# A change to a kernel

A Trainium2 kernel in raw Bass. Each change is traced through the code before it is run; then its result is given, and at the end why.

## The inputs

From the reference program:

~~~python
kernel_name = 'mk_perceiver_d2_seqx_r2_5f44da'
~~~

The reference program's inputs, by name, type and shape:

~~~text
x: float32 [1, 256, 512]
ctx_1024: float32 [1, 25088, 512]
L0_xattn_W: float32 [512, 1024]
L0_xattn_b: float32 [512]
L0_attn_Wqkv: float32 [1536, 512]
L0_attn_bqkv: float32 [1536]
L0_attn_Wo: float32 [512, 512]
L0_attn_bo: float32 [512]
L0_ffn_gate_w: float32 [16, 512]
L0_ffn_gate_bias: float32 [16]
L0_ffn_w1: float32 [16, 384, 512]
L0_ffn_w2: float32 [16, 512, 384]
L0_ffn_w3: float32 [16, 384, 512]
L0_ffn_ws1: float32 [384, 512]
L0_ffn_ws2: float32 [512, 384]
L0_ffn_ws3: float32 [384, 512]
L1_xattn_Wq: float32 [512, 512]
L1_xattn_bq: float32 [512]
L1_xattn_Wk: float32 [512, 512]
L1_xattn_bk: float32 [512]
L1_xattn_Wv: float32 [512, 512]
L1_xattn_bv: float32 [512]
L1_xattn_Wo: float32 [512, 512]
L1_xattn_bo: float32 [512]
L1_attn_w_qkv: float32 [512, 1536]
L1_attn_b_qkv: float32 [1536]
L1_attn_w_o: float32 [512, 512]
L1_attn_b_o: float32 [512]
L1_ffn_gate_w: float32 [512, 8]
L1_ffn_gate_b: float32 [8]
L1_ffn_w1: float32 [8, 512, 2048]
L1_ffn_b1: float32 [8, 2048]
L1_ffn_w2: float32 [8, 2048, 512]
L1_ffn_b2: float32 [8, 512]
L1_ffn_ln_g: float32 [512]
L1_ffn_ln_b: float32 [512]
~~~

## The kernel

This version passes the check below. Parts that the changes do not touch are left out, as marked.

~~~python
from contextlib import ExitStack
import numpy as np
import concourse.bass as bass
from concourse import mybir
P = 128
F32 = mybir.dt.float32
F32R = mybir.dt.float32r
ALU = mybir.AluOpType
ACT = mybir.ActivationFunctionType
AX = mybir.AxisListType
D = 512
NC = 4
NCTX = 25088
GT = 256
NG = NCTX // GT
NT = NCTX // P
NCH = 4 * NT
NST = (NG - 2) // 3
NPAIR = NG // 2
H = 16
SCALE = float(1.0 / np.sqrt(np.float32(32.0)))
NEG = -1.0e30
C_L0Q, C_L0K, C_L1XQ, C_L1XK, C_L1AQ, C_L1AK = 0, 4, 8, 12, 16, 20
R_L0X, R_L0V, R_L0O, R_XV, R_XO, R_AV, R_AO = range(7)
BSLOT = [0, 1, 2, 3, 0, 1, 2]
NPC = 32
LATE_V = {
    763: [(128, 0)], 765: [(128, 1)], 767: [(128, 2)], 769: [(129, 0), (129, 1)], 771: [(129, 2)],
    773: [(130, 0), (130, 1)], 775: [(130, 2)], 777: [(131, 0), (131, 1)], 779: [(131, 2)],
# ... lines 30 to 37 stand in the diff
d_x d_bc d_wkv d_bi0 d_bi1 d_bi2 d_bi3 d_c0 d_c1 d_c2 d_c3 d_v0 d_v1 d_v2 d_v3 d_v4 d_v5 d_vkept
d_l0x d_wa d_wao d_f0 d_f1 d_g0 d_raw0 d_raw1 d_raw2 d_wx d_wo d_s0 d_s1 d_q d_u0 d_u1 d_wl
d_p0 d_p1 d_p2 d_ln d_b2 d_b1 d_out
dve_seq pool_seq const ln_var ln_rstd ln_xn turned xt_dve xt_act
wkv_hi wv_dve wv_pool wk_pool sums early_hi early_lo early_mm early_out p1_mm x_bias mean_rhs mean_mm x_mean
bq_scaled qk_mm qk_out av_mm av_out x_abias sc_mm sc_max sc_exp sc_rcp scaled turn_mm turn_dve turn_act amix_mm amix_out ao_mm x_attn
f0_xs f0_xs_act f0_hi f0_lo f0_plo f0_up f0_silu f0_mul f0_hhi f0_hlo f0_dn f0_acc gate_mm gate_sig gate_comb
ctx_hi ctx_lo kp_mm k_hi k_lo kr_out kr_hi kr_lo q_mm q_out q_split vp_mm v_out s_mm s_max s_exp s_rcp vs mix_mm ot_dve ot_act xo_mm x_xo x_xbias
f1_xs f1_xs_act f1_hi f1_lo f1_plo f1_up f1_gelu f1_hhi f1_hlo f1_dn f1_acc g1_mm g1_sub g1_exp g1_comb g1_turn g1_pt b2_mm b2_out f1_half x_lnb y_out
""".split()
class Tally:
    def __init__(self, sem):
        self.sem, self.n = sem, 0
    def up(self, by=1):
        self.n += by
        return by
class Waits:
    def __init__(self, e, sems):
        self.e, self.sems, self.passed = e, sems, {}
    def wait_ge(self, name, value):
        if self.passed.get(name, 0) < value:
            self.passed[name] = value
            self.e.wait_ge(self.sems[name], value)
KEPT = range(2 * NST - 15, 2 * NST - 6)
LAST_Q = NST - 1
def ring_place(r):
    return r if r < KEPT.start else r - len(KEPT)
def cs_place(q):
    return 3 if q == LAST_Q else q % 3
def pair_v(n):
    return [2 * q + j for q in range(NST) for j in range(2) if (3 * q + 2) // 2 == n]
def v_tile(n):
    return 6 * (n // 4) + n % 4
def v_count(t):
    return 4 * (t // 6) + t % 6 + 1 if t % 6 < 4 else 0
def due_k(k):
    return (k // 8 + 2, (k % 8) // 2) if k % 2 == 0 and k // 8 + 2 < NG else None
# ... lines 75 to 82 stand in the diff
    return "turn_dve", (16 - len(TURN_ACT)) * u + sum(m not in TURN_ACT for m in range(n + 1))
def lo0(x, m):
    return ("f0_plo", m + 1) if x == 0 and m < 2 else ("f0_lo", 3 * x + m - 1)
def lo1(n, h):
    return ("f1_plo", 2 * h + 2) if n == 0 else ("f1_lo", 4 * (n - 1) + 2 * h + 2)
def build(nc, a):
    ctx = ExitStack()
    with ctx:
        def sb(name, shape, dt=F32, over=None):
            return (over or ctx).enter_context(nc.sbuf_tensor(name, shape, dt))
        X = sb("X", [P, 2, D])
        XT = sb("XT", [P, NC, 256])
        BI = sb("BI", [P, 4, D])
        BC = sb("BC", [P, 24])
        ident = sb("ident", [P, P])
        mask0 = sb("mask0", [P, 384])
        mask1 = sb("mask1", [P, 256])
        lt = sb("lt", [P, 256])
        st = sb("st", [P, 2, 6])
        mv = sb("mv", [P, 2, 2])
        rstd = sb("rstd", [P, 2])
        half = sb("half", [P, 2])
        bq = sb("bq", [P, 2, NC])
        small = sb("small", [P, 1024])
        PB = ctx.enter_context(nc.psum_tensor("PB", [P, 8, 512], F32))
        vscr = nc.dram_tensor("v_scr", (2 * NST, P, D), F32, kind="Internal").ap()
        def bank(b, o=0, n=512):
            return PB[:, b, o:o + n]
        kv_life, ffn_life, life = ExitStack(), ExitStack(), ExitStack()
        WKV = sb("WKV", [P, 4, NC, D], F32R, kv_life)
        RAW = sb("RAW", [P, 3, NC * GT], over=kv_life)
        WF = sb("WF", [P, 2, 3, 1536], over=ffn_life)
        W0 = sb("W0", [P, 4096], over=life)
        AR = sb("AR", [P, 12288], over=life)
        early = ExitStack()
        CS = sb("CS", [P, 4, 2, NC, GT], F32R, early)
        early.close()
        WA = sb("WA", [P, 8192], over=life)
        life.close()
        life = ExitStack()
        WS = sb("WS", [P, 2, 3, 2, 1536], F32R, life)
        XS = sb("XS", [P, 2, NC, 256], F32R, life)
        HS = sb("HS", [P, 2, 3, 2, 256], F32R, life)
        HF = sb("HF", [P, 2, 3, 256], over=life)
# ... lines 127 to 132 stand in the diff
        QS = sb("QS", [P, 4, NC, 256], F32R, life)
# ... lines 134 to 145 stand in the diff
        RW = sb("RW", [P, 3, 4096], over=ctx)
        WSA = sb("WSA", [P, 2, 2, 2048], F32R)
        AL = sb("AL", [P, 12288], over=life)
        life.close()
        WSB = sb("WSB", [P, 2, 2, 2048], F32R)
        XS1 = sb("XS1", [P, 2, NC, 256], F32R)
        HS1 = sb("HS1", [P, 4, 2, 256], F32R)
        HF1 = sb("HF1", [P, 4, 256])
        LN = sb("LN", [P, 2, D])
        MS = sb("MS", [P, 1024])
        ACC = sb("ACC", [P, 2, D])
        XNM = sb("XNM", [P, 2, D])
        S = {name: ctx.enter_context(nc.semaphore(name)) for name in SEMAPHORES}
        wraw = WF[:, 0].rearrange("p m f -> p (m f)")[:, 0:2048]
        VR = RAW[:, :, :].rearrange("p r f -> p (r f)").rearrange("p (r n) -> p r n", r=6)
        VKEPT = WF[:, 1].rearrange("p m f -> p (m f)").rearrange("p (r n) -> p r n", r=len(KEPT))
        def v_place(r):
            return VKEPT[:, r - KEPT.start] if r in KEPT else VR[:, ring_place(r) % 6]
        sums = small[:, 0:4 * NG]
        csum = small[:, 400:404]
        w0 = W0[:, :].rearrange("p (m c n) -> p m c n", m=2, c=NC)
        SBC = AR[:, 10240:10752].rearrange("p (c i) -> p c i", c=NC)
        class Attention:
            def __init__(self, u, W, A, PT, cq, ck, rv, ro, d_w, mask, blocks, roll):
                NB = len(blocks)
                self.u, self.cq, self.ck, self.rv, self.ro, self.d_w = u, cq, ck, rv, ro, d_w
                self.mask, self.blocks, self.roll, self.NB, self.W = mask, blocks, roll, NB, 128 * NB
                w = self.W
                self.XN = A[:, 9216:10240].rearrange("p (i n) -> p i n", i=2)
                self.QT = A[:, 0:1024].rearrange("p (c i) -> p c i", c=NC)
                self.KT = A[:, 1024:2048].rearrange("p (c i) -> p c i", c=NC)
                self.V = A[:, 2048:3072].rearrange("p (i n) -> p i n", i=2)
                self.SM = A[:, 3072:3072 + 16 * w].rearrange("p (b s w) -> p b s w", b=4, s=4)
                self.PT = [z.rearrange("p (s w) -> p s w", s=4) for z in PT]
                self.ATT = A[:, 11264:12288].rearrange("p (c i) -> p c i", c=NC)
                self.wq = W[:, 0:6144].rearrange("p (c n) -> p c n", c=NC)
                self.wo = W[:, 6144:8192].rearrange("p (c n) -> p c n", c=NC)
                self.rng = {i: [z for z, (q, _) in enumerate(blocks) if q == i] for i in range(2)}
        nm_a = small[:, 0:32].rearrange("p (b s i) -> p b s i", b=4, i=2)
        su_a = small[:, 32:64].rearrange("p (h i) -> p h i", i=2)
        rc_a = small[:, 64:96].rearrange("p (h i) -> p h i", i=2)
        WL = RW[:, 1:3, :].rearrange("p r f -> p (r f)")
# ... lines 188 to 194 left out
        XNX = EE[:, 2].rearrange("p s i -> p (s i)").rearrange("p (i n) -> p i n", i=2)
# ... lines 196 to 200 left out
        wqx = EE[:, 0:2].rearrange("p b s i -> p (b s i)").rearrange("p (c n) -> p c n", c=NC)
        qf = EE[:, 3].rearrange("p c i -> p (c i)")
        nm, su, rc = (small[:, o:o + 4 * RING].rearrange("p (b s) -> p b s", b=RING) for o in (0, 32, 64))
        KBANK = ((6, 2, 3, 7), (6, 2, 3, 4))
        VBANK = {1: 7}
        def k_done(g, part):
            return (("k_hi", "k_lo")[part], 4 * g + 4) if g < 2 else (("kr_hi", "kr_lo")[part], 4 * (g - 2) + 4)
# ... lines 208 to 216 left out
        def stack_q(e, s, quarters):
            for q in quarters:
                e.dma_start(
                    QS[32 * q:32 * q + 32, s, :, :].bitcast(F32),
                    QHL[32 * s:32 * s + 32, q // 2, :, :].bitcast(F32)).then_inc(S["d_q"], 16)
        def sync_program(e):
            w = Waits(e, S)
            def load_bias(r):
                s = BSLOT[r]
                e.dma_start(BI[:, s, :], a["brow"][r:r + 1, :].to_broadcast([P, D])).then_inc(S[f"d_bi{s}"], 16)
# ... lines 227 to 280 left out
            e.dma_start(small[:, 0:80], a["l0g"]).then_inc(S["d_g0"], 16)
            def load_ctx(g):
                if g >= 3:
                    w.wait_ge("ctx_lo", g - 2)
                e.dma_start(RAW[:, g % 3, :], a["ctx"][g]).then_inc(S[f"d_raw{g % 3}"], 16)
            for b in range(6):
                w.wait_ge(f"d_v{b}", 16 * len(range(b, ring_place(2 * NST), 6)))
            for g in range(3):
                load_ctx(g)
            for x in range(2, 17):
                load0(x)
            w.wait_ge("f0_acc", 34)
            e.dma_start(wqx, a["l1x"][:, 0:2048].rearrange("p (c n) -> p c n", c=NC)).then_inc(S["d_wx"], 16)
            def stack_k(g):
                if g >= 2:
                    w.wait_ge("s_mm", 16 * (g - 2) + 16)
                for part in range(2):
                    w.wait_ge(*k_done(g, part))
                    for s in range(4):
                        for q in (part, part + 2):
                            e.dma_start(
                                STK[32 * q:32 * q + 32, g % 2, s, :, :].bitcast(F32),
                                KHL[32 * s:32 * s + 32, g % 2, part, :, :].bitcast(F32)).then_inc(S[f"d_s{g % 2}"], 16)
            def fetch_v(t):
                if t >= 4:
                    w.wait_ge("vs", 4 * (t - 4) + 4)
                r = 2 * (t // 6) + t % 2
                e.dma_start(V[:, t % 4, :], vscr[r]).then_inc(S[f"d_u{t % 2}"], 16)
            load_ctx(3)
            stack_k(0)
            load_ctx(4)
            w.wait_ge("q_split", 1)
            for s in range(3):
                stack_q(e, s, range(4))
            stack_k(1)
            load_ctx(5)
            for k in range(NCH):
                t, c = k // 4, k % 4
                g = t // 2
                if k % 8 == 7 and g + 2 < NG:
                    stack_k(g + 2)
                if c == 0 and (t + 2) % 6 in (4, 5) and t + 2 < NT:
# ... lines 323 to 335 stand in the diff
            w.wait_ge("av_mm", 4)
            load_piece(1)
            e.dma_start(LN[:, :, :], a["lngb"].unsqueeze(0).to_broadcast([P, 2, D])).then_inc(S["d_ln"], 16)
            e.dma_start(b2, a["b2"]).then_inc(S["d_b2"], 16)
            e.dma_start(MS[:, 512:680], a["l1g"]).then_inc(S["d_b1"], 16)
            w.wait_ge("ao_mm", 4)
            load_piece(2)
            for n in range(3, NPC):
                load_piece(n)
            for i in range(2):
                w.wait_ge("y_out", i + 1)
                e.dma_start(a["out"][:, i, :], X[:, i, :]).then_inc(S["d_out"], 16)
            w.wait_ge("d_out", 32)
        def tensor_program(e):
            w = Waits(e, S)
            def idle_products(n, b):
                for _ in range(n):
                    e.matmul(bank(b, 0, 128), ident[:, :], ident[:, :], start=True, stop=True)
            def turn_x(u, b=0, idle=(0, 0)):
                w.wait_ge("const", 1)
                for i in range(2):
                    idle_products(idle[i], 5)
                    w.wait_ge("ln_xn", 2 * u + i + 1)
                    for c in range(NC):
                        m = e.transpose(bank(b + c // 2, 256 * (c % 2) + 128 * i, 128),
                                        xns[u][:, i, 128 * c:128 * c + 128], ident[:, :])
                        if i and c % 2:
                            m.then_inc(S["turned"], 1)
            def wait_xt(u):
                if u != 2 and u != 5:
                    w.wait_ge("xt_dve", (1, 2, 0, 3, 5)[u])
                w.wait_ge("xt_act", (1, 2, 4, 5, 7, 9)[u])
            def early_v(r, parts):
                q, j = r // 2, 128 * (r % 2)
                w.wait_ge("early_hi", q + 1)
                if r >= 3:
                    w.wait_ge("early_out", r - 2)
                for z in parts:
                    xh, wh = PASSES[z]
                    if wh:
                        w.wait_ge("wv_dve", 3)
                        w.wait_ge("wv_pool", 1)
                    if xh:
                        w.wait_ge("early_lo", q + 1)
                    for c in range(NC):
                        w.wait_ge("wkv_hi", c + 1)
                        m = e.matmul(bank(5 + r % 3), CS[:, cs_place(q), xh, c, j:j + 128], WKV[:, 2 + wh, c, :],
# ... lines 383 to 404 left out
            def attention(A):
# ... lines 406 to 413 left out
                def project(c, qk):
                    z = 2 * c + qk
                    if z >= 2:
                        w.wait_ge("qk_out", 8 * u + z - 1)
                    elif u == 0:
                        w.wait_ge("early_out", 2 * LAST_Q + 1)
                    o = 512 * qk + 128 * c
                    for k in range(NC):
                        m = e.matmul(bank(6 + qk, 0, 256), A.wq[:, k, o:o + 128], XT[:, k, :],
                                     start=(k == 0), stop=(k == NC - 1))
                    m.then_inc(S["qk_mm"], 1)
# ... lines 425 to 430 left out
                def scores(c):
                    w.wait_ge("qk_out", 8 * u + 2 * c + 2)
                    if c:
                        w.wait_ge("sc_max", 3 * (4 * u + c - 1) + 1)
                    for i in range(2):
                        z0, nz = A.rng[i][0], len(A.rng[i])
                        j0 = A.blocks[z0][1]
                        for s in range(4):
                            r = slice(32 * s, 32 * s + 32)
                            m = e.matmul(bank(s, 128 * z0, 128 * nz), A.QT[r, c, 128 * i:128 * i + 128],
                                         A.KT[r, c, 128 * j0:128 * (j0 + nz)], start=True, stop=True)
                    m.then_inc(S["sc_mm"], 1)
# ... lines 443 to 454 left out
                def mix(c):
                    for s in range(4):
                        w.wait_ge(*turned_by(u, 4 * c + s))
                    w.wait_ge("av_out", 2 * u + 2)
                    if c >= 2:
                        w.wait_ge("amix_out", 4 * u + c - 1)
                    for z, (i, j) in enumerate(A.blocks):
                        for s in range(4):
                            h = 4 * c + s
                            m = e.matmul(
                                PB[32 * s:32 * s + 32, 6 + c % 2, 128 * i:128 * i + 128],
                                A.V[:, j, 32 * h:32 * h + 32], A.PT[c % 2][:, s, 128 * z:128 * z + 128],
                                start=(z == A.rng[i][0]), stop=(z == A.rng[i][-1]), skip_group_check=True)
                    m.then_inc(S["amix_mm"], 1)
# ... lines 469 to 477 left out
                project(0, 0)
                project(0, 1)
                project(1, 0)
                scores(0)
                for c in range(1, NC):
                    project(c, 1)
                    if c + 1 < NC:
                        project(c + 1, 0)
                    else:
                        values(0)
                    scores(c)
# ... lines 489 to 492 left out
                mix(0)
                mix(1)
# ... lines 495 to 497 left out
                mix(2)
                project_out(1, 0)
                mix(3)
# ... lines 501 to 508 left out
            def up0(x, k):
                r, n = x % 2, 3 * x + k
                if n >= 3:
                    w.wait_ge("f0_mul", n - 2)
                for u in range(2):
                    w.wait_ge("f0_hi", 3 * x + u + 1)
                    w.wait_ge("f0_xs", 1)
                    w.wait_ge("f0_xs_act", 1)
                    for z, (wh, xh) in enumerate(UP_PASSES):
                        if wh:
                            w.wait_ge(*lo0(x, u))
                        if xh:
                            w.wait_ge("f0_xs", 3)
                        wt = WS[:, r, u, wh, :].rearrange("p (c n) -> p c n", c=NC)
                        for c in range(NC):
                            m = e.matmul(bank(k, 256 * u, 256), wt[:, c, 128 * k:128 * k + 128], XS[:, xh, c, :],
                                         start=(z == 0 and c == 0), stop=(z == 2 and c == 3))
                m.then_inc(S["f0_up"], 1)
            def down0(x, i):
                r = x % 2
                w.wait_ge(*lo0(x, 2))
                if x >= 2:
                    w.wait_ge("f0_acc", 2 * (x - 2) + i + 1)
                for k in range(3):
                    w.wait_ge("f0_hlo", 3 * x + k + 1)
                    for z, (hh, wh) in enumerate(PASSES):
                        wt = WS[:, r, 2, wh, :].rearrange("p (k n) -> p k n", k=3)
                        m = e.matmul(bank(4 + 2 * r + i), HS[:, r, k, hh, 128 * i:128 * i + 128], wt[:, k, :],
                                     start=(k == 0 and z == 0), stop=(k == 2 and z == 2))
                m.then_inc(S["f0_dn"], 1)
            for k in range(3):
                up0(0, k)
            wait_xt(2)
            w.wait_ge("d_g0", 16)
            for i in range(2):
                for c in range(NC):
                    m = e.matmul(bank(3, 16 * i, 16), XT[:, c, 128 * i:128 * i + 128], gw0[:, c, :],
                                 start=(c == 0), stop=(c == NC - 1))
            m.then_inc(S["gate_mm"], 1)
            for x in range(1, 17):
                for k in range(3):
                    up0(x, k)
                    if k:
# ... lines 552 to 564 stand in the diff
                if part == 0:
                    w.wait_ge("ctx_lo", g + 1)
                    if n == 1:
                        w.wait_ge("k_lo", 4)
                    elif n:
                        w.wait_ge("v_out", n)
                xh, wh = PASSES[part]
                for c in range(NC):
                    m = e.matmul(bank(VBANK.get(n, 5)), CTX[:, g % 3, xh, c, j:j + 128], WKV[:, 2 + wh, c, :],
                                 start=(part == 0 and c == 0), stop=(part == 2 and c == 3))
                if part == 2:
                    m.then_inc(S["vp_mm"], 1)
            def scores(k, half):
                t, c = k // 4, k % 4
                g, j = t // 2, 128 * (t % 2)
                w.wait_ge(f"d_s{g % 2}", 256 * (g // 2 + 1))
                if k >= 2:
                    w.wait_ge("s_exp", 2 * (k - 2) + half + 1)
                for s in (2 * half, 2 * half + 1):
                    m = e.matmul(bank(2 * (k % 2) + half, 256 * (s % 2), 256), STK[:, g % 2, s, c, j:j + 128],
                                 QS[:, s, c, :], start=True, stop=True)
                m.then_inc(S["s_mm"], 1)
            def mix(k):
                t, c, b = k // 4, k % 4, k % RING
                w.wait_ge("vs", k + 1)
                for s in range(4):
                    m = e.matmul(
                        PB[32 * s:32 * s + 32, 6 + c // 2, 256 * (c % 2):256 * (c % 2) + 256],
                        VS[:, b, 32 * s:32 * s + 32], EE[:, b, s, :],
                        start=(t == 0 and c % 2 == 0), stop=(t == NT - 1), skip_group_check=True)
                m.then_inc(S["mix_mm"], 1)
            for ch, kb in enumerate(KBANK[0]):
                project_k(0, ch, kb)
            turn_x(3)
            wait_xt(3)
            w.wait_ge("d_wx", 16)
            for c4 in range(NC):
                for c in range(NC):
                    m = e.matmul(bank(2 + c4, 0, 256), wqx[:, c, 128 * c4:128 * c4 + 128], XT[:, c, :],
                                 start=(c == 0), stop=(c == NC - 1))
                m.then_inc(S["q_mm"], 1)
            for ch, kb in enumerate(KBANK[1]):
                w.wait_ge("q_out", ch)
                project_k(1, ch, kb)
            w.wait_ge("q_split", 1)
            for n in range(2):
# ... lines 611 to 633 stand in the diff
                for c in range(2):
                    e.matmul(bank(2 + i), OT[:, c, 128 * i:128 * i + 128], WO[:, c, :], start=(c == 0), stop=False)
            w.wait_ge("ot_act", 1)
            for i in range(2):
                for c in range(2, NC):
                    m = e.matmul(bank(2 + i), OT[:, c, 128 * i:128 * i + 128], WO[:, c, :],
                                 start=False, stop=(c == NC - 1))
                m.then_inc(S["xo_mm"], 1)
            attention(attn[1])
            turn_x(5, 6, (0, 10))
            idle_products(2, 5)
            def up1(n):
                pc, f = n // 4, n % 4
                w.wait_ge("f1_hi", 4 * pc + 2)
                w.wait_ge("f1_xs", 1)
                w.wait_ge("f1_xs_act", 1)
                if n >= 4:
                    w.wait_ge("f1_gelu", n - 3)
                for z, (wh, xh) in enumerate(UP_PASSES):
                    if wh:
                        w.wait_ge(*lo1(pc, 0))
                    if xh:
                        w.wait_ge("f1_xs", 3)
                    w1 = WS1[pc % 2][:, 0, wh, :].rearrange("p (c n) -> p c n", c=NC)
                    for c in range(NC):
                        m = e.matmul(bank(n % 4, 0, 256), w1[:, c, 128 * f:128 * f + 128], XS1[:, xh, c, :],
                                     start=(z == 0 and c == 0), stop=(z == 2 and c == 3))
                m.then_inc(S["f1_up"], 1)
            def down1(n, i):
                pc, f = n // 4, n % 4
                x, fc = n // 16, n % 16
                w.wait_ge("f1_hlo", n + 1)
                w.wait_ge(*lo1(pc, 1))
                if fc == 0 and x == 1:
                    w.wait_ge("b2_out", 2)
                if fc == 0 and x >= 2:
                    w.wait_ge("f1_acc", 2 * (x - 2) + i + 1)
                for z, (hh, wh) in enumerate(PASSES):
                    w2 = WS1[pc % 2][:, 1, wh, :].rearrange("p (f n) -> p f n", f=4)
                    m = e.matmul(bank(4 + 2 * (x % 2) + i), HS1[:, n % 4, hh, 128 * i:128 * i + 128], w2[:, f, :],
                                 start=(fc == 0 and z == 0), stop=(fc == 15 and z == 2))
                if i:
                    m.then_inc(S["f1_dn"], 1)
                elif n == 127:
# ... lines 678 to 704 left out
        def scalar_program(e):
# ... lines 706 to 816 left out
            def k_hi(g, ch, kb=4):
                w.wait_ge("kp_mm", 4 * g + ch + 1)
                e.activation(KHL[:, g % 2, 0, ch, :], bank(kb, 0, GT), ACT.Identity,
                             bias=BC[:, C_L1XK + ch:C_L1XK + ch + 1]).then_inc(S["k_hi"], 1)
            def exps(k, half):
                b = k % RING
                w.wait_ge("s_max", 2 * k + half + 1)
                if k >= RING:
                    w.wait_ge("mix_mm", k - RING + 1)
                for s in (2 * half, 2 * half + 1):
                    m = e.activation(EE[:, b, s, :], bank(2 * (k % 2) + half, 256 * (s % 2), 256), ACT.Exp,
                                     bias=nm[:, b, s:s + 1], accum_out=su[:, b, s:s + 1])
                m.then_inc(S["s_exp"], 1)
            for ch, kb in enumerate(KBANK[0]):
                k_hi(0, ch, kb)
            move_xt(3)
            for ch, kb in enumerate(KBANK[1]):
                k_hi(1, ch, kb)
                if ch:
                    w.wait_ge("q_split", 1)
                    stack_q(e, 3, ((0,), (1,), (2, 3))[ch - 1])
            for k in range(NCH):
                exps(k, 0)
                exps(k, 1)
            w.wait_ge("mix_mm", NCH)
            e.activation(OT[:, 2:4, :].rearrange("p c i -> p (c i)"), bank(7), ACT.Copy).then_inc(S["ot_act"], 1)
# ... lines 843 to 872 left out
        def vector_program(e):
# ... lines 874 to 900 left out
            for n in range(NPAIR):
                w.wait_ge(f"d_c{n % 4}", 16 * (n // 4 + 1))
                e.tensor_reduce(
                    sums[:, 8 * n:8 * n + 8], AR[:, 2048 * (n % 4):2048 * (n % 4) + 2048].rearrange("p (g f) -> p g f", f=GT),
# ... lines 905 to 1126 left out
            def split_hi(g, parts=range(2)):
                w.wait_ge(f"d_raw{g % 3}", 16 * (g // 3 + 1))
                if g >= 3:
                    w.wait_ge("kp_mm", 4 * (g - 3) + 4)
# ... lines 1131 to 1135 left out
            def split_lo(g):
                w.wait_ge("ctx_hi", 2 * g + 2)
                e.tensor_tensor(CTX[:, g % 3, 1, :, :].rearrange("p c j -> p (c j)"), RAW[:, g % 3, :],
                                CTX[:, g % 3, 0, :, :].rearrange("p c j -> p (c j)").bitcast(F32),
                                ALU.subtract).then_inc(S["ctx_lo"], 1)
            def k_lo(g, ch, kb=4):
                w.wait_ge("k_hi", 4 * g + ch + 1)
                e.scalar_tensor_tensor(
                    out=KHL[:, g % 2, 1, ch, :], in0=bank(kb, 0, GT), scalar=BC[:, C_L1XK + ch:C_L1XK + ch + 1],
                    in1=KHL[:, g % 2, 0, ch, :].bitcast(F32), op0=ALU.add, op1=ALU.subtract).then_inc(S["k_lo"], 1)
            def k_raw(g, ch):
                n = 4 * (g - 2) + ch
                w.wait_ge("kp_mm", 4 * g + ch + 1)
                if n >= 2:
                    w.wait_ge("kr_lo", n - 1)
                e.tensor_scalar(KR[:, n % 2, :], bank(4, 0, GT), BC[:, C_L1XK + ch:C_L1XK + ch + 1], None,
                                ALU.add).then_inc(S["kr_out"], 1)
            def v_out(n):
                t = v_tile(n)
                w.wait_ge("vp_mm", n + 1)
                if t >= 4:
                    w.wait_ge("vs", 4 * (t - 4) + 4)
                e.tensor_tensor(V[:, t % 4, :], bank(VBANK.get(n, 5)), BI[:, BSLOT[R_XV], :], ALU.add).then_inc(S["v_out"], 1)
            def maxima(k, half):
                w.wait_ge("s_mm", 2 * k + half + 1)
                e.tensor_reduce(
                    nm[:, k % RING, 2 * half:2 * half + 2], bank(2 * (k % 2) + half).rearrange("p (s i) -> p s i", s=2),
                    axis=AX.X, op=ALU.max, negate=True).then_inc(S["s_max"], 1)
            def reciprocals(k):
                w.wait_ge("s_exp", 2 * k + 2)
                e.reciprocal(rc[:, k % RING, :], su[:, k % RING, :]).then_inc(S["s_rcp"], 1)
            split_hi(0)
            split_lo(0)
            for i in range(2):
                add0(16, i)
                if i:
                    normalised(3, 0)
                w.wait_ge("f0_acc", 33 + i)
                moments(X, i)
            normalised(3, 1)
            for ch, kb in enumerate(KBANK[0]):
                k_lo(0, ch, kb)
            move_xt(3)
            split_hi(1)
            split_lo(1)
            for c4 in range(NC):
                w.wait_ge("q_mm", c4 + 1)
                e.tensor_scalar(qf[:, 256 * c4:256 * c4 + 256], bank(2 + c4, 0, 256),
                                BC[:, C_L1XQ + c4:C_L1XQ + c4 + 1], SCALE, ALU.add, ALU.mult).then_inc(S["q_out"], 1)
            hl = [QHL[:, h].rearrange("p c j -> p (c j)") for h in range(2)]
            w.wait_ge("q_out", NC)
            e.tensor_copy(hl[0], qf).then_inc(seq.sem, seq.up())
            e.wait_ge(seq.sem, seq.n)
            e.tensor_tensor(hl[1], qf, hl[0].bitcast(F32), ALU.subtract).then_inc(S["q_split"], 1)
            split_hi(2)
            for ch, kb in enumerate(KBANK[1]):
                k_lo(1, ch, kb)
# ... lines 1193 to 1211 stand in the diff
            e.tensor_copy(OT[:, 0:2, :].rearrange("p c i -> p (c i)"), bank(6)).then_inc(S["ot_dve"], 1)
            w.wait_ge("x_xbias", 2)
            for i in range(2):
                w.wait_ge("xo_mm", i + 1)
                e.tensor_tensor(X[:, i, :], X[:, i, :], bank(2 + i), ALU.add).then_inc(S["x_xo"], 1)
                w.wait_ge("x_xo", i + 1)
                moments(X, i)
            for i in range(2):
                normalised(4, i)
            attention(attn[1])
            split_xt(5, XS1, "f1_xs")
            def split1(n, h):
                src = RW[:, n % 3, 2048 * h:2048 * h + 2048]
                for p in range(2):
                    z = slice(1024 * p, 1024 * p + 1024)
                    w.wait_ge("f1_hi", 4 * n + 2 * h + p + 1)
                    e.tensor_tensor(WS1[n % 2][:, h, 1, z], src[:, z], WS1[n % 2][:, h, 0, z].bitcast(F32),
                                    ALU.subtract).then_inc(S["f1_lo"], 1)
            def hidden1(n):
                w.wait_ge("f1_gelu", n + 1)
                if n >= 4:
                    w.wait_ge("f1_dn", n - 3)
                e.tensor_copy(HS1[:, n % 4, 0, :], HF1[:, n % 4, :]).then_inc(S["f1_hhi"], 1)
            def add1(x, i):
                if x == 7 and i == 0:
                    w.wait_ge("f1_half", 1)
                else:
                    w.wait_ge("f1_dn", 16 * x + 16)
                w.wait_ge("f1_acc" if x else "b2_out", 2 * (x - 1) + i + 1 if x else 2)
                e.scalar_tensor_tensor(
                    out=ACC[:, i, :], in0=bank(4 + 2 * (x % 2) + i), scalar=comb1[:, i, x:x + 1], in1=ACC[:, i, :],
                    op0=ALU.mult, op1=ALU.add).then_inc(S["f1_acc"], 1)
            mxv, sv = small[:, 160:162], small[:, 162:164]
            l3, t3, b3 = (z.rearrange("p (i n) -> p i n", i=2) for z in (lg1, t81, bank(7, 0, 16)))
            def logits_less_max():
                w.wait_ge("g1_mm", 1)
                w.wait_ge("d_b1", 16)
                e.tensor_tensor(l3, b3, gbb.unsqueeze(1).to_broadcast([P, 2, 8]), ALU.add).then_inc(seq.sem, seq.up())
                e.wait_ge(seq.sem, seq.n)
                e.tensor_scalar(lg1, lg1, 1.0 / 0.9, None, ALU.mult).then_inc(seq.sem, seq.up())
                e.wait_ge(seq.sem, seq.n)
                e.tensor_reduce(mxv, l3, axis=AX.X, op=ALU.max).then_inc(seq.sem, seq.up())
# ... lines 1254 to 1305 left out
        def gpsimd_program(e):
# ... lines 1307 to 1382 left out
                for k in range(3):
                    w.wait_ge("f0_hhi", 3 * x + k + 1)
                    e.tensor_tensor(HS[:, x % 2, k, 1, :], HF[:, 1, k, :], HS[:, x % 2, k, 0, :].bitcast(F32),
                                    ALU.subtract).then_inc(S["f0_hlo"], 1)
            for i in range(2):
                rstd_of(3, i)
            def split_lo(g, parts):
                for c in parts:
                    w.wait_ge("ctx_hi", 2 * g + c // 2 + 1)
                    m = e.tensor_tensor(CTX[:, g % 3, 1, c, :], RAW[:, g % 3, GT * c:GT * c + GT],
                                        CTX[:, g % 3, 0, c, :].bitcast(F32), ALU.subtract)
                    if c == NC - 1:
                        m.then_inc(S["ctx_lo"], 1)
            def scale_v(k):
                b, t, c = k % RING, k // 4, k % 4
                w.wait_ge("s_rcp", k + 1)
                if v_count(t):
                    w.wait_ge("v_out", v_count(t))
                else:
                    w.wait_ge(f"d_u{t % 2}", 16 * (t // 6 + 1))
                e.tensor_tensor(
                    VS[:, b, :].rearrange("p (s d) -> p s d", s=4),
                    V[:, t % 4, 128 * c:128 * c + 128].rearrange("p (s d) -> p s d", s=4),
                    rc[:, b, :].unsqueeze(2).to_broadcast([P, 4, 32]), ALU.mult).then_inc(S["vs"], 1)
            def k_high(g, ch):
                n = 4 * (g - 2) + ch
                w.wait_ge("kr_out", n + 1)
                if ch == 0:
                    w.wait_ge(f"d_s{g % 2}", 256 * (g // 2))
                e.tensor_copy(KHL[:, g % 2, 0, ch, :], KR[:, n % 2, :]).then_inc(S["kr_hi"], 1)
            def k_low(g, ch):
                n = 4 * (g - 2) + ch
                w.wait_ge("kr_hi", n + 1)
                e.tensor_tensor(KHL[:, g % 2, 1, ch, :], KR[:, n % 2, :], KHL[:, g % 2, 0, ch, :].bitcast(F32),
                                ALU.subtract).then_inc(S["kr_lo"], 1)
            split_lo(2, range(NC))
            for k in range(NCH):
                if k >= 1:
                    scale_v(k - 1)
                if k % 2 and due_k(k - 1):
                    k_high(*due_k(k - 1))
                    if k % 8 == 7:
# ... lines 1425 to 1432 stand in the diff
                    z = slice(1024 * p, 1024 * p + 1024)
                    w.wait_ge("f1_hi", 2 * h + p + 1)
                    e.tensor_tensor(WSA[:, h, 1, z], RW[:, 0, 2048 * h:2048 * h + 2048][:, z],
                                    WSA[:, h, 0, z].bitcast(F32), ALU.subtract).then_inc(S["f1_plo"], 1)
            for i in range(2):
                rstd_of(4, i)
            w.wait_ge("ln_xn", 10)
            split1(0)
            split1(1)
            attention(attn[1])
            for i in range(2):
                rstd_of(5, i)
            for n in range(128):
                w.wait_ge("f1_hhi", n + 1)
                e.tensor_tensor(HS1[:, n % 4, 1, :], HF1[:, n % 4, :], HS1[:, n % 4, 0, :].bitcast(F32),
                                ALU.subtract).then_inc(S["f1_hlo"], 1)
            for i in range(2):
                rstd_of(6, i)
        block = ctx.enter_context(nc.Block())
        @block.sync
        def _(e):
            sync_program(e)
        @block.tensor
        def _(e):
            tensor_program(e)
        @block.scalar
        def _(e):
            scalar_program(e)
        @block.vector
        def _(e):
            vector_program(e)
        @block.gpsimd
        def _(e):
            gpsimd_program(e)
def layout(inp):
    f = {k: np.asarray(v) for k, v in inp.items()}
    def rows(w):
        return w.reshape(-1, P, w.shape[-1]).transpose(1, 0, 2)
    def cols(v):
        return v.reshape(-1, P).T
    def flat(*parts):
        return np.ascontiguousarray(np.concatenate([p.reshape(P, -1) for p in parts], axis=1))
    def rep(v):
        return np.broadcast_to(v.reshape(1, -1), (P, v.size))
    ctx = f["ctx_1024"].reshape(NG, GT, NC, P).transpose(0, 3, 2, 1).reshape(NG, P, NC * GT)
    w = f["L0_xattn_W"]
    qkv = f["L1_attn_w_qkv"].reshape(D, H, 3, 32).transpose(0, 2, 1, 3).reshape(D, 3 * D)
    bq = f["L1_attn_b_qkv"].reshape(H, 3, 32).transpose(1, 0, 2).reshape(3, D)
    b0 = f["L0_attn_bqkv"].reshape(3, D)
# ... lines 1482 to 1490 left out
    return {
        "x": np.ascontiguousarray(f["x"].reshape(2, P, D).transpose(1, 0, 2)),
        "ctx": np.ascontiguousarray(ctx),
        "wkv": flat(rows(f["L1_xattn_Wk"]), rows(f["L1_xattn_Wv"])),
        "l0x": flat(rows(w[:, :D].T), rows(w[:, D:].T)),
        "l0a": flat(rows(f["L0_attn_Wqkv"].T), rows(f["L0_attn_Wo"].T)),
        "l1a": flat(rows(qkv), rows(f["L1_attn_w_o"])),
        "l1x": flat(rows(f["L1_xattn_Wq"]), rows(f["L1_xattn_Wo"])),
# ... lines 1499 to 1508 left out
def kernel(**inputs):
# ... lines 1510 to 1515 left out
    aps["out"] = nc.dram_tensor("out_x", (P, 2, D), F32, kind="ExternalOutput").ap()
# ... lines 1517 to 1519 left out
    return np.ascontiguousarray(np.asarray(y).transpose(1, 0, 2)).reshape(1, 256, D)
~~~

## The check

Each version is built for the chip and then run in the instruction-level simulator with its race detector on. The run must end, and the outputs must be finite and agree with the reference within bounds. A version can fail by a data race, a semaphore race, a deadlock, NaN or inf, wrong values, a read of memory that it has not written, or a refusal by the build. The simulator fills memory that was never written with NaN and refuses most reads of bytes that still belong to an earlier tile.

## Change 1, to the kernel above

~~~diff
--- before.py
+++ after.py
@@ -30,8 +30,8 @@
 }
 TURN_BANK = (4, 5, 0, 1)
 TURN_ACT = (0, 1, 9, 11, 13, 15)
-MIX = 4
-RING = 6
+MIX = 5
+RING = 7
 PASSES = ((0, 0), (0, 1), (1, 0))
 UP_PASSES = ((0, 0), (1, 0), (0, 1))
 SEMAPHORES = """
@@ -75,8 +75,8 @@
 def due_v(k):
     if k in LATE_V:
         return LATE_V[k]
-    n = (k + 14) // 6
-    return [(n, (k + 14) % 6 // 2)] if k % 2 and n < 128 else []
+    n = (k + 16) // 6
+    return [(n, (k + 16) % 6 // 2)] if k % 2 and n < 128 else []
 def turned_by(u, n):
     if n in TURN_ACT:
         return "turn_act", len(TURN_ACT) * u + TURN_ACT.index(n) + 1
@@ -127,6 +127,11 @@
         life.close()
         ffn_life.close()
         life = ExitStack()
+        late = ExitStack()
+        sb("in_front", [P, 9, NC, GT], over=late)
+        OT = sb("OT", [P, NC, 256], over=late)
+        WO = sb("WO", [P, NC, D], over=late)
+        late.close()
         CTX = sb("CTX", [P, 3, 2, NC, GT], F32R, life)
         KHL = sb("KHL", [P, 2, 2, NC, GT], F32R, life)
         STK = sb("STK", [P, 2, 4, NC, GT], F32R, life)
@@ -134,12 +139,11 @@
         V = sb("V", [P, 4, D], over=life)
         KR = sb("KR", [P, 2, GT], over=life)
         VS = sb("VS", [P, RING, P], over=life)
-        EE = sb("EE", [P, RING, 4, 256], over=life)
-        OT = sb("OT", [P, NC, 256], over=life)
         q_life = ExitStack()
+        sb("ee_front", [P, 4, 4, 256], over=q_life)
         QHL = sb("QHL", [P, 2, NC, 256], F32R, q_life)
         q_life.close()
-        WO = sb("WO", [P, NC, D], over=life)
+        EE = sb("EE", [P, RING, 4, 256], over=life)
         life.close()
         kv_life.close()
         life = ExitStack()
@@ -323,13 +327,12 @@
                     fetch_v(t + 2)
                 if k % 8 == 5 and g + 6 < NG:
                     load_ctx(g + 6)
-                if k == 40:
-                    w.wait_ge("d_q", 256)
-                    e.dma_start(WO[:, :, :], a["l1x"][:, 2048:4096].rearrange("p (c n) -> p c n", c=NC)).then_inc(S["d_wo"], 16)
             def load_piece(n):
                 if n >= 3:
                     w.wait_ge(*lo1(n - 3, 1))
                 e.dma_start(RW[:, n % 3, :], a["l1f"][n]).then_inc(S[f"d_p{n % 3}"], 16)
+            w.wait_ge("s_mm", 2 * (NCH - 8))
+            e.dma_start(WO[:, :, :], a["l1x"][:, 2048:4096].rearrange("p (c n) -> p c n", c=NC)).then_inc(S["d_wo"], 16)
             w.wait_ge("vp_mm", v_count(NT - 1))
             e.dma_start(WL, a["l1a"]).then_inc(S["d_wl"], 16)
             load_piece(0)
@@ -552,13 +555,15 @@
                         down0(x - 1, k - 1)
             down0(16, 0)
             down0(16, 1)
-            def project_k(g, ch, kb=4):
+            def project_k(g, ch, kb=4, passes=range(3)):
                 w.wait_ge("ctx_lo", g + 1)
-                for z, (wh, xh) in enumerate(PASSES):
+                for z in passes:
+                    wh, xh = PASSES[z]
                     for c in range(NC):
                         m = e.matmul(bank(kb, 0, GT), WKV[:, wh, c, 128 * ch:128 * ch + 128], CTX[:, g % 3, xh, c, :],
                                      start=(z == 0 and c == 0), stop=(z == 2 and c == 3))
-                m.then_inc(S["kp_mm"], 1)
+                if z == 2:
+                    m.then_inc(S["kp_mm"], 1)
             def project_v(n, part):
                 t = v_tile(n)
                 g, j = t // 2, 128 * (t % 2)
@@ -611,23 +616,35 @@
                 for part in range(3):
                     project_v(n, part)
             project_v(2, 0)
+            project_v(2, 1)
             w.wait_ge("k_lo", 8)
             w.wait_ge("d_q", 256)
-            for k in range(NCH):
-                scores(k, 0)
+            def project(k, part):
                 if due_k(k):
                     g, ch = due_k(k)
-                    if k:
+                    if k and not part:
                         w.wait_ge("kr_out", 4 * (g - 2) + ch)
-                    project_k(g, ch)
-                for n, part in due_v(k):
-                    project_v(n, part)
-                scores(k, 1)
+                    project_k(g, ch, passes=((0, 1), (2,))[part])
+                elif part:
+                    for n, z in due_v(k):
+                        project_v(n, z)
+            for k in range(NCH):
+                first, last = k % MIX == 0, k % MIX == MIX - 1
+                scores(k, 0)
+                if first:
+                    scores(k, 1)
+                project(k, 0)
+                if last:
+                    project(k, 1)
+                if not first:
+                    scores(k, 1)
+                if not last:
+                    project(k, 1)
                 if k % MIX == MIX - 1:
                     for n in range(max(k - MIX - 1, 0), k - 1):
                         mix(n)
-            mix(NCH - 2)
-            mix(NCH - 1)
+            for n in range(NCH - NCH % MIX - 2, NCH):
+                mix(n)
             w.wait_ge("ot_dve", 1)
             w.wait_ge("d_wo", 16)
             for i in range(2):
@@ -1193,19 +1210,19 @@
             for n in range(2):
                 v_out(n)
             for k in range(NCH):
+                if k and due_k(k - 1):
+                    k_raw(*due_k(k - 1))
                 maxima(k, 0)
                 maxima(k, 1)
                 if k >= 1:
                     reciprocals(k - 1)
-                if due_k(k):
-                    k_raw(*due_k(k))
                 for n, part in due_v(k):
                     if part == 2:
                         v_out(n)
                 if k in (8, 9):
                     w.wait_ge("d_bi0", 32)
                     e.tensor_tensor(X[:, k - 8, :], X[:, k - 8, :], BI[:, BSLOT[R_XO], :], ALU.add).then_inc(S["x_xbias"], 1)
-                if k % 8 in (2, 3) and k // 8 + 3 < NG:
+                if k % 8 in (0, 1) and k // 8 + 3 < NG:
                     split_hi(k // 8 + 3, (k % 2,))
             reciprocals(NCH - 1)
             w.wait_ge("mix_mm", NCH - 2)
@@ -1425,8 +1442,8 @@
                         k_low(*due_k(k - 1))
                 if k % 8 in (2, 4, 6) and due_k(k - 2):
                     k_low(*due_k(k - 2))
-                if 3 <= k % 8 <= 6 and k // 8 + 3 < NG:
-                    split_lo(k // 8 + 3, (k % 8 - 3,))
+                if 1 <= k % 8 <= 4 and k // 8 + 3 < NG:
+                    split_lo(k // 8 + 3, (k % 8 - 1,))
             scale_v(NCH - 1)
             def split1(h):
                 for p in range(2):
~~~

### Trace

1. Hunks in order.
   - `MIX` 4→5, `RING` 6→7: slots of EE, VS, nm, su, rc.
   - `due_v`: offset 14→16.
   - New `late` stack: `in_front`, OT and WO are placed where CTX/KHL/STK begin.
   - VS grows. QHL now sits behind `ee_front`, and EE is allocated over both.
   - Sync: the WO load moves from k == 40 to after the loop, behind `s_mm`.
   - Tensor: `project_k` takes passes; `project_v(2, 1)` comes early; `project(k, part)` interleaves with scores; the tail of mixes changes.
   - Vector: `k_raw` moves one trip later, `split_hi` two trips earlier.
   - GpSimd: `split_lo` moves two trips earlier.

2. Addresses, in bytes per partition from CTX: CTX 0–24576, KHL –40960, STK –73728, QS –90112, V –98304, KR –100352, VS –103936 (7×512), EE 103936–132608. The old end was 140288, so the space shrinks. QHL is at 103936+16384 = 120320–128512, which is EE slots 4 and 5. OT starts at 9·4096 = 36864 and ends at 40960, which is exactly KHL[:, 1, 1]. WO is 40960–49152, which is STK[:, 0, 0:2].

3. Does `exps(4)` overwrite QHL while stack_q still reads it? The sync queue issues 3·4 and the scalar queue 4 of these DMAs: 16·16 = 256. Tensor runs `w.wait_ge("d_q", 256)` before any `scores`, and `exps` waits on `s_max`, which waits on `s_mm`. The Trainium skill's DMA page says data has landed only at the full increment; 256 is the full total of all sixteen. wqx, XNX and qf are slots 0–3, clear of QHL, so DVE reading qf and writing `hl` does not overlap.

4. What lay under the new QHL before? WF is 36864 long, WS reaches 110592, XS 118784, HS 131072, HF 137216. QHL lies over HS. DVE writes it after `q_mm`, which follows `d_wx`, issued after `f0_acc` 34; every `down0` has ended and HS is dead. XNX at 112128–116224 lies over XS; `normalised(3, 0)` comes after `add0(16, 1)`, past all `up0` reads. That is covered too.

5. WO over STK[0]. Its last group is g = 96, k = 768..775. The sync wait is `2 * (NCH - 8)` = 1552 = both halves of k = 0..775. The new loop always issues (k,0), (k,1), (k+1,0), and matmuls complete in program order (the TensorE page of the Trainium skill), so 1552 means STK[0] has been read. The last stack into it landed before, by `d_s0` ≥ 256·49. Group 97 uses STK[1]. The removed `d_q` wait guarded the old alias with QHL, and that alias is gone.

6. OT over KHL[1, 1]. The last writer is `k_low` for g = 97, and the last readers are the stack_k(97) DMAs. DVE copies after `mix_mm` ≥ 782, which implies scores of k = 781, which waited `d_s1` ≥ 256·49. Scalar waits for 784. Both are ordered.

7. Later tensors. With WKV and RAW taking 45056 before CTX, RW ends 4096 past CTX's start, and WSA takes 4096–36864, stopping exactly at OT. AL starts at 36864: QT lies over OT, and KT and V over WO. QT and KT follow `qk_mm` of attention 1, V follows `av_mm`; both are on the tensor queue behind the output products. Could XN hit WO? It starts at 36864+36864 = 73728, beyond it. WL and piece 0 still wait for `v_count(195)` = 132, issued at k = 779, and the last K projection is k = 766.

8. Ring of 7. `exps(k)` waits `mix_mm` ≥ k−6, meaning mix(k−7) has freed EE, VS (through `vs`), rc and su. nm, su and rc need 28 columns each at 0, 32 and 64, so nothing overlaps. Mixes: k=4 gives 0..2, k=9 gives 3..7, k=779 gives 773..777; the tail starts at 784−4−2 = 778 and ends at 783. All are covered once, in order.

9. Can the longer batch deadlock? At k = 14 `scores(14, 1)` needs `exps(12)`, which needs `mix_mm` 6; 8 were issued at k = 9. Then mix(12) needs `vs` 13, from `reciprocals(12)` in DVE trip 13, whose scores are already issued. At the end `exps(783)` needs 777 mixes; 778 exist after k = 779. No cycle here.

10. V schedule. k = 1: 17 → n = 2, part 2, after parts 0 and 1 before the loop. k = 3, 5, 7: n = 3, parts 0, 1, 2. Last: 751+16 = 767 → n = 127, part 2. LATE_V begins at 763. DVE uses the same function. `v_out(4)` at k = 13, t = 6, waits `vs` 12: scale_v(11) runs in GpSimd trip 12 from DVE's trip 12. In general n = 4a completes at 24a−11 and needs `vs` 24a−12, available one trip before; the others have more slack.

11. K projections. Passes (0, 1) then (2,): start at z=0,c=0, stop and increment at z=2. The scores between them use banks 0–3, K uses bank 4, V bank 5. V runs on odd k, so `elif part` loses none. The default `range(3)` still increments. Bank 4 is reused after `kr_out` 4(g−2)+ch, the previous chunk's read. For k = 2 that read is in DVE trip 1, whose `kp_mm` 9 was issued in tensor trip 0, so there is no cycle. Last due is 766, handled by DVE trip 767. KR's wait `kr_lo` n−1 is met by GpSimd's `k_low` at trip k−2 or earlier. `k_high` for chunk k in GpSimd trip k+1 meets `k_raw` at the head of DVE trip k+1.

12. Earlier splits. `split_hi(4)` at k = 8 replaces group 1, whose V tile 3 (n=3) finishes in tensor trip 7. In general n = 4a+3 ends at 24a+7 and the split is at 24a+8; the last case is 751 then 752. Any V wait inside `split_hi` stands in lines left out; the producer is issued in the preceding trip, so such a wait can be met, and `due_v` and the split both moved two trips. K's own wait is printed. GpSimd trips 1, 2 need the hi half from DVE trip 0, and trips 3, 4 the one from trip 1. `ctx_lo` for group k//8+3 arrives in that block, before `project_k` needs it in the next. `load_ctx(g + 6)` at k%8 = 5 waits `ctx_lo` g+4, produced at trip 4. For part 0 of n = 4a+2 at 24a−3, group 3a+1 was split in the block before.

13. Weighing: no missing order, changed value or cycle is found in the printed lines. The riskiest new access is the WO load over STK[0], closed by `w.wait_ge("s_mm", 2 * (NCH - 8))`; next is EE over QHL, closed by the `d_q` wait. The unseen V wait in `split_hi` is the remaining doubt. The forecast is a pass.

Verdict before the run: it passes the check (chance of passing: 86 in 100).

### Result

The version passed the check. It also gave the right result on a Trainium2 chip.

## Why change 1 passed

A near version failed with a data race:

~~~text
RaceCondition: Single-core race (core 0)
WRITE(WSA) without proper synchronization with prior op READ(WO) which is PE instruction #15121, but this WRITE is only synchronized with PE instructions through #15114.
Prior Instruction I-21142 :  PE Matmult out=[dt.float32@PB_set+1536:[[4096, 128], [1, 512]]] in=[dt.float32@WO_set+1024:[[2048, 128], [1, 512]], dt.float32@OT_set+640:[[1024, 128], [1, 128]]] start_tensor_calc=False stop_tensor_calc=False tile_size=(128, 128) tile_position=(0, 0) 
[cut]
~~~

From that version to this one:

~~~diff
--- before.py
+++ after.py
@@ -129,5 +129,5 @@
         life = ExitStack()
         late = ExitStack()
-        sb("khl_front", [P, 3, NC, GT], over=late)
+        sb("in_front", [P, 9, NC, GT], over=late)
         OT = sb("OT", [P, NC, 256], over=late)
         WO = sb("WO", [P, NC, D], over=late)
~~~

The easiest place to break is the new home of OT and WO. In bytes from the start of CTX, WKV and RAW take 45056 in front of it and RW takes 49152, so RW ends at 4096. `WSA` then spans 4096 to 36864. In this version `sb("in_front", [P, 9, NC, GT], over=late)` puts OT at 36864 and WO at 40960 to 49152, just clear of WSA.

In the near version three units in front put OT at 12288 and WO at 16384 to 24576, inside WSA. The message names that pair: a WRITE to WSA against the PE read `WO_set+1024` with `OT_set+640`, output `PB_set+1536`. That is the product of c = 2, i = 1 into bank 3. The write is ordered only through PE instruction #15114, likely the end of the mixes, since #15121 fits the seventh of eight output products. The writer's engine is not named, and the scalar lines that make `f1_hi` are left out.

The rule comes from the message: a write over reused bytes must be ordered after the last read. The weight split may therefore run beside the output products only if the bytes differ. The WO load over STK is separately held by `w.wait_ge("s_mm", 2 * (NCH - 8))`, 1552.

The trace in hindsight. The forecast was right. Step 7 decided it: "WSA takes 4096–36864, stopping exactly at OT" recounts correctly and is the boundary that the near version crossed. Step 13 ranks the WO load over STK[0] as the riskiest access; the near run shows the WSA boundary mattered too. 

Step 7 assumes that attention 1 works in AL, and step 12 leaves a V wait in `split_hi` open; both rest on left-out lines. WSB, which reuses the bytes of OT and WO from 36864, was not examined, and its first writer is left out. The pass settles these for the simulator, and the chip run separately gave the right result.

To carry over. When a buffer is moved onto reused bytes by a spacer allocation, add up in bytes every later tensor over that range, and check that each one's first writer waits for the moved buffer's last reader, or that the ranges do not meet.
